# A change to a kernel

A Trainium2 kernel in raw Bass. Each change is traced through the code before it is run; then its result is given, and at the end why.

## The inputs

From the reference program:

~~~python
kernel_name = 'mk_macaron_d2_jaxref_r8_eb6f60'
~~~

The reference program's inputs, by name, type and shape:

~~~text
L0_attn_x: float32 [32, 256, 128]
L0_attn_splat_centers: float32 [16, 16, 8]
L0_attn_splat_deltas: float32 [16, 16, 8]
L0_attn_splat_log_scales: float32 [16, 16]
L0_attn_splat_log_amplitudes: float32 [16, 16]
L0_attn_movement_scale: float32 []
L0_attn_temperature: float32 []
L0_attn_qkv_w: float32 [384, 128]
L0_attn_out_w: float32 [128, 128]
L0_ffn_W1: float32 [128, 32]
L0_ffn_b1: float32 [32]
L0_ffn_W2: float32 [32, 8]
L0_ffn_b2: float32 [8]
L0_ffn_Wa: float32 [8, 128, 512]
L0_ffn_Wb: float32 [8, 512, 128]
L1_attn_W: float32 [128, 384]
L1_attn_b: float32 [384]
L1_ffn_Win: float32 [128, 64]
L1_ffn_bin_: float32 [64]
L1_ffn_W1: float32 [64, 16]
L1_ffn_b1: float32 [64, 16]
L1_ffn_W2: float32 [64, 16]
L1_ffn_b2: float32 [64]
L1_ffn_Wout: float32 [64, 128]
L1_ffn_bout: float32 [128]
~~~

## The kernel

This version passes the check below. Parts that the changes do not touch are left out, as marked.

~~~python
import math
from contextlib import ExitStack
import concourse.bass as bass
from concourse import mybir
F32 = mybir.dt.float32
F16 = mybir.dt.float16
BF16 = mybir.dt.bfloat16
I32 = mybir.dt.int32
U32 = mybir.dt.uint32
ALU = mybir.AluOpType
ACT = mybir.ActivationFunctionType
AX = mybir.AxisListType
P = 128
SAMPLES = 32
TOKENS = 256
TILES = TOKENS // P
EPS = 1e-5
ZONES, ZONE_HIDDEN, TOP_K, ROUTER_H = 8, 512, 3, 32
CHUNKS = ZONE_HIDDEN // P
# ... lines 20 to 23 left out
GROUP = 32
# ... lines 25 to 35 left out
QUARTER = SPLINES // 2
CHUNK_KNOTS = P // QUARTER
MASKED = -9000000000000000.0
# ... lines 39 to 44 stand in the diff
class Chain:
    def __init__(self, engine, semaphore, base=0):
        self.engine, self.semaphore, self.base, self.n = engine, semaphore, base, 0
    def __call__(self, instruction):
        self.n += 1
        instruction.then_inc(self.semaphore, 1)
        self.engine.wait_ge(self.semaphore, self.base + self.n)
def tile_of(x_res, sample, tile=None):
    if isinstance(sample, int):
        rows = x_res[:, TILES * sample:TILES * (sample + 1), :]
    else:
        rows = x_res[:, bass.ds(sample * TILES, TILES), :]
    return rows if tile is None else rows[:, tile, :]
class RowNorm:
    def __init__(self, nc, s, ctx, stage, buffers, depth=2):
        sb, sem = sb_maker(nc, ctx), sem_maker(nc, ctx, stage)
        self.nc, self.s = nc, s
        self.stats = sb(stage + "_stats", [P, TILES, 6], F32)
        self.moments = [sb(f"{stage}_moments{i}", [P, TILES, 2], F32) for i in range(depth)]
        self.shifted = sb(stage + "_shifted", [P, TILES], F32)
        self.rstd = [sb(f"{stage}_rstd{i}", [P, TILES], F32) for i in range(depth)]
        self.out = [sb(f"{stage}_normed{i}", [P, TILES, P], F32) for i in range(buffers)]
        self.stats_ready, self.moments_ready, self.shifted_ready, self.rstd_ready, self.ready = (
            sem(n) for n in ("stats_ready", "moments_ready", "shifted_ready", "rstd_ready", "norm_ready"))
    def statistics(self, dve, b, parity):
# ... lines 70 to 73 left out
        value = b + 1 if isinstance(b, int) else dve.to_reg(b + 1)
# ... lines 75 to 79 left out
    def power(self, pool, b, parity):
        pool.wait_ge(self.moments_ready, b + 1)
        wait(pool, self.rstd_ready, b)
        self.nc.gpsimd.tensor_tensor(self.shifted[:, :], self.moments[parity][:, :, 1], self.s.eps[:, 0:TILES],
                                     ALU.add).then_inc(self.shifted_ready, 1)
        pool.wait_ge(self.shifted_ready, b + 1)
        wait(pool, self.ready, b - 1)
        self.nc.gpsimd.tensor_tensor(self.rstd[parity][:, :], self.shifted[:, :], self.s.minus_half[:, 0:TILES],
                                     ALU.pow).then_inc(self.rstd_ready, 1)
    def powers(self, pool, after=None):
        def power(b, parity):
            self.power(pool, b, parity)
# ... lines 92 to 102 left out
    def apply(self, dve, b, parity, out):
        dve.wait_ge(self.rstd_ready, b + 1)
        for t in range(TILES):
            last = self.nc.vector.tensor_scalar(out[:, t, :], tile_of(self.s.x_res, b, t),
                                                self.moments[parity][:, t, 0:1], self.rstd[parity][:, t:t + 1],
                                                ALU.subtract, ALU.mult)
        last.then_inc(self.ready, 1)
class PairNorm:
    def __init__(self, nc, s, ctx, stage, buffers):
        sb, sem = sb_maker(nc, ctx), sem_maker(nc, ctx, stage)
        self.nc, self.s = nc, s
        self.stats = sb(stage + "_stats", [P, PAIR, 6], F32)
        self.moments = [sb(f"{stage}_moments{i}", [P, PAIR, 2], F32) for i in range(2)]
        self.shifted = sb(stage + "_shifted", [P, PAIR], F32)
        self.rstd = [sb(f"{stage}_rstd{i}", [P, PAIR], F32) for i in range(2)]
        self.out = [sb(f"{stage}_normed{i}", [P, PAIR, P], F32) for i in range(buffers)]
        self.stats_ready, self.moments_ready, self.shifted_ready, self.rstd_ready, self.ready = (
            sem(n) for n in ("stats_ready", "moments_ready", "shifted_ready", "rstd_ready", "norm_ready"))
# ... lines 121 to 125 left out
        value = p + 1 if isinstance(p, int) else dve.to_reg(p + 1)
# ... lines 127 to 131 left out
    def power(self, pool, p, parity):
        pool.wait_ge(self.moments_ready, p + 1)
        wait(pool, self.rstd_ready, p)
        self.nc.gpsimd.tensor_tensor(self.shifted[:, :], self.moments[parity][:, :, 1], self.s.eps[:, :],
                                     ALU.add).then_inc(self.shifted_ready, 1)
        pool.wait_ge(self.shifted_ready, p + 1)
        wait(pool, self.ready, p - 1)
        self.nc.gpsimd.tensor_tensor(self.rstd[parity][:, :], self.shifted[:, :], self.s.minus_half[:, :],
                                     ALU.pow).then_inc(self.rstd_ready, 1)
    def apply(self, dve, p, parity, out):
        dve.wait_ge(self.rstd_ready, p + 1)
        for t in range(PAIR):
            last = self.nc.vector.tensor_scalar(out[:, t, :], pair_of(self.s.x_res, p, t),
                                                self.moments[parity][:, t, 0:1], self.rstd[parity][:, t:t + 1],
                                                ALU.subtract, ALU.mult)
        last.then_inc(self.ready, 1)
def pair_of(x_res, p, tile=None):
    if isinstance(p, int):
        rows = x_res[:, PAIR * p:PAIR * (p + 1), :]
    else:
        rows = x_res[:, bass.ds(p * PAIR, PAIR), :]
# ... lines 153 to 158 left out
def sb_maker(nc, ctx):
    return lambda name, shape, dt: ctx.enter_context(nc.sbuf_tensor(name, shape, dt))
def ps_maker(nc, ctx):
    return lambda name, shape: ctx.enter_context(nc.psum_tensor(name, shape, F32))
SPENT = []
def sem_maker(nc, ctx, stage):
    def make(name):
        SPENT.append(nc.alloc_semaphore(f"{stage}_{name}"))
        return SPENT[-1]
    return make
# ... lines 169 to 172 left out
def load_and_constants(nc, s, a):
    with ExitStack() as ctx:
        sem = sem_maker(nc, ctx, "load")
# ... lines 176 to 200 left out
        for half in range(2):
# ... lines 202 to 217 left out
        with nc.Block() as block:
            @block.sync
            def _(sp):
                for dst, src in loads[:2]:
                    sp.dma_start(dst, src, allow_slow_non_contiguous=True).then_inc(loaded, 16)
                sp.dma_start(s.x_res[:, :, :],
                             a["L0_attn_x"].rearrange("b (t p) d -> p (b t) d", p=P)).then_inc(s.x_loaded, 16)
                for dst, src in loads[2::3]:
                    sp.dma_start(dst, src, allow_slow_non_contiguous=True).then_inc(loaded, 16)
                sp.wait_ge(loaded, 16 * (len(loads) - len(loads[4::3])))
                sp.wait_ge(loaded_by_pool, 16 * len(loads[4::3]))
            @block.scalar
            def _(act):
                for dst, src in loads[3::3]:
                    act.dma_start(dst, src, allow_slow_non_contiguous=True).then_inc(loaded, 16)
            @block.gpsimd
            def _(pool):
# ... lines 235 to 246 left out
            @block.vector
            def _(dve):
# ... lines 249 to 254 stand in the diff
                nc.vector.memset(s.ones16[:, :], 1.0)
                nc.vector.memset(s.zero_cols[:, :], 0.0)
                for quarter in (1, 3):
                    nc.vector.memset(s.spline_b2[quarter * QUARTER:(quarter + 1) * QUARTER, :], 0.0)
def prepare_zones(nc, s):
    with ExitStack() as ctx:
        sb, ps, sem = sb_maker(nc, ctx), ps_maker(nc, ctx), sem_maker(nc, ctx, "zonew")
        row_max = sb("zonew_row_max", [P, 2], F32)
        all_max = sb("zonew_all_max", [1, 2], F32)
        power = sb("zonew_power", [1, 2], F32)
        powers = sb("zonew_powers", [P, 2], F32)
# ... lines 266 to 268 left out
        maxima, turned, power_ready, spread_ready, links = (
            sem(n) for n in ("maxima", "turned", "power_ready", "spread_ready", "links"))
        with nc.Block() as block:
            @block.vector
            def _(dve):
# ... lines 274 to 278 left out
                dve.wait_ge(turned, 1)
# ... lines 280 to 298 left out
            def _(pe):
                pe.wait_ge(maxima, 1)
                for k in range(2):
                    last = nc.tensor.matmul(spread[0:1, k * P:(k + 1) * P], row_max[:, k:k + 1], s.ident32[:, :],
                                            start=True, stop=True)
                last.then_inc(turned, 1)
                pe.wait_ge(power_ready, 1)
                nc.tensor.matmul(spread[:, 0:2], s.ones_row[:, :], power[:, :],
                                 start=True, stop=True).then_inc(spread_ready, 1)
def prepare_splats(nc, s):
    with ExitStack() as ctx:
        sb, ps, sem = sb_maker(nc, ctx), ps_maker(nc, ctx), sem_maker(nc, ctx, "splatw")
# ... lines 311 to 326 left out
        turned = ps("splatw_turned", [P, 4 * P])
        consts = ps("splatw_consts", [P, 2, P])
        (transposed, act_done, temp_ready, links, wide_ready, consts_ready) = (
            sem(n) for n in ("transposed", "act_done", "temp_ready", "links", "wide_ready", "consts_ready"))
# ... lines 331 to 344 left out
            def _(act):
                nc.scalar.activation(scales[:, :], s.log_scales[:, :], ACT.Exp).then_inc(act_done, 1)
                nc.scalar.activation(sig[:, :], s.movement[:, :], ACT.Sigmoid).then_inc(act_done, 1)
                act.wait_ge(temp_ready, 1)
                nc.scalar.activation(log_temp[:, :], temp[:, :], ACT.Ln).then_inc(act_done, 1)
# ... lines 350 to 412 left out
def prepare_splines(nc, s):
    with ExitStack() as ctx:
        sb, ps, sem = sb_maker(nc, ctx), ps_maker(nc, ctx), sem_maker(nc, ctx, "splinew")
        own_spline = sb("splinew_own_spline", [P, QUARTER], F32)
        slot = sb("splinew_slot", [P, QUARTER], F32)
# ... lines 418 to 421 left out
        links, rows_ready, bias_ready = (sem(n) for n in ("links", "rows_ready", "bias_ready"))
        with nc.Block() as block:
            @block.vector
            def _(dve):
# ... lines 426 to 446 left out
            def _(sp):
                sp.wait_ge(s.x_loaded, 16)
            @block.tensor
            def _(pe):
                pe.wait_ge(rows_ready, 1)
                for quarter, kept in enumerate(((), (), (), (1, 3))):
# ... lines 453 to 455 left out
                                         start=(n == 0), stop=(n == len(kept) - 1))
                    if not kept:
# ... lines 458 to 523 stand in the diff
        best = sb(stage + "_best", [SAMPLES, 8], F32)
        best_at = sb(stage + "_best_at", [SAMPLES, 8], U32)
        column = sb(stage + "_column", [SAMPLES, 4], F32)
        zone_number = sb(stage + "_zone_number", [SAMPLES, TOP_K], F32)
# ... lines 528 to 546 stand in the diff
                                 start=False, stop=True).then_inc(logits_ready, 1)
                pe.wait_ge(chosen, 1)
                for k in range(TOP_K):
                    to = slice(k * SAMPLES, (k + 1) * SAMPLES)
                    nc.tensor.matmul(spread[:, to], weights[:, k, :], s.ident32[0:SAMPLES, 0:SAMPLES],
                                     start=True, stop=True)
                    last = nc.tensor.matmul(numbers[:, to], zone_number[:, k:k + 1],
                                            s.ident32[0:SAMPLES, 0:SAMPLES], start=True, stop=True)
# ... lines 555 to 560 stand in the diff
                act.wait_ge(max_ready, 1)
                nc.scalar.activation(probs[:, :], logits[:, :], ACT.Exp, bias=column[:, MAX:MAX + 1],
# ... lines 563 to 568 stand in the diff
                nc.vector.tensor_reduce(column[:, MAX:MAX + 1], logits[:, :], AX.X, ALU.max,
                                        negate=True).then_inc(max_ready, 1)
                dve.wait_ge(exp_ready, 1)
                link(nc.vector.reciprocal(column[:, INVERSE:INVERSE + 1], column[:, SUM:SUM + 1]))
                link(nc.vector.tensor_scalar(probs[:, :], probs[:, :], column[:, INVERSE:INVERSE + 1], None, ALU.mult))
# ... lines 574 to 578 left out
                nc.vector.tensor_scalar(weights[:, :, :], best[:, 0:TOP_K].unsqueeze(2).to_broadcast([SAMPLES, TOP_K, P]),
                                        column[:, INVERSE:INVERSE + 1], None, ALU.mult).then_inc(chosen, 1)
                dve.wait_ge(spread_ready, 1)
# ... lines 582 to 584 left out
                for digit, number, to in ((1, number_row[:, 1, :], SAMPLES), (2, number_row[:, 2, :], SAMPLES),
                                          (TOP_K, number_row[:, 0, 1:SAMPLES], SAMPLES - 1),
                                          (TOP_K + 1, number_row[:, 1, 1:SAMPLES], SAMPLES - 1)):
                    link(nc.vector.scalar_tensor_tensor(code[:, 0:to], number, float(ZONES ** digit), code[:, 0:to],
                                                        ALU.mult, ALU.add))
                nc.vector.tensor_copy(s.zone_code[:, :], code[:, :])
# ... lines 591 to 617 stand in the diff
                    last.then_inc(first, 1)
                def second_product(u, b, k, parity, zone):
                    pe.wait_ge(split, u + 1)
                    if k == 0:
                        wait(pe, added, b - 1)
# ... lines 623 to 631 left out
                def turn_back(b, parity):
                    pe.wait_ge(copied, b + 1)
                    for t in range(TILES):
# ... lines 635 to 683 stand in the diff
                    scale = s.unit_scale[:, bass.ds(b + k * SAMPLES, 1)]
                    nc.vector.tensor_scalar(hid_hi[k][:, :, :], hidden[k][:, :, :], scale, None,
                                            ALU.mult).then_inc(high, 1)
                    dve.wait_ge(high, u + 1)
                    nc.vector.scalar_tensor_tensor(hid_lo[k][:, :, :], hidden[k][:, :, :], scale,
# ... lines 689 to 718 stand in the diff
        linear = sb(stage + "_linear", [P, 2, TOKENS], F32)
        square = sb(stage + "_square", [P, 2, TOKENS], F32)
        queries, keys = ([sb(f"{stage}_{n}{i}", [P, FTILES, TOKENS], F32) for i in range(DEEP)]
# ... lines 722 to 731 left out
        (normt_done, linear_done, values_done, features_half, features_done, fill_done, negmax_turned, logits_done,
         mix_done, parts_turned, mixed_turned, out_done) = (
            sem(n) for n in ("normt_done", "linear_done", "values_done", "features_half", "features_done", "fill_done",
                             "negmax_turned", "logits_done", "mix_done", "parts_turned", "mixed_turned", "out_done"))
        normt_kept, linear_kept, queries_kept, keys_kept, exp_done, parts_kept, mixed_kept = (
            sem(n) for n in ("normt_kept", "linear_kept", "queries_kept", "keys_kept", "exp_done", "parts_kept",
                             "mixed_kept"))
        values_kept, max_done, shifted, shared, added, link_share = (
            sem(n) for n in ("values_kept", "max_done", "shifted", "shared", "added", "link_share"))
        squared, centered_ready = sem("squared"), sem("centered_ready")
        def misc_left(engine, of, user):
            slot, n = of - LEAD[user], ORDER.index(user)
            while True:
                slot, n = slot - (n == 0), (n - 1) % len(ORDER)
                name, of = ORDER[n], slot + LEAD[ORDER[n]]
# ... lines 747 to 750 left out
            semaphore, count = {"values": (values_kept, of + 1), "normed": (normt_kept, of + 1),
                                "linear": (linear_kept, of + 1), "parts1": (shared, 2 * of + 2),
                                "mixed": (mixed_kept, of + 1), "out": (added, of + 1),
                                "shift0": (shifted, 2 * of + 1), "parts0": (shared, 2 * of + 1),
# ... lines 755 to 765 stand in the diff
            return not isinstance(b, int) or 0 <= b + lead < SAMPLES
        def head_rows(g):
            return slice(GROUP * g, GROUP * (g + 1))
        with nc.Block() as block:
            @block.tensor
            def _(pe):
                def turn_norm(b):
                    pe.wait_ge(norm_ready, b + 1)
# ... lines 774 to 997 left out
            def _(dve):
                def statistics(b, at):
                    wait(dve, norm_ready, b - DEEP + 1)
                    norm.statistics(dve, b, at)
# ... lines 1002 to 1019 left out
                def share(b, half):
                    dve.wait_ge(parts_turned, 2 * b + half + 1)
                    link = Chain(dve, link_share, 2 * b + half)
                    parts = misc_ps[:, :].rearrange("p (k n c) -> p k n c", k=TILES, c=GROUP)
# ... lines 1024 to 1028 left out
                def add(b):
                    dve.wait_ge(out_done, b + 1)
                    rows = tile_of(s.x_res, b)
                    nc.vector.tensor_tensor(rows, rows, misc_ps[:, 0:TOKENS].rearrange("p (t d) -> p t d", t=TILES),
                                            ALU.add).then_inc(added, 1)
                def slot(b, at):
                    after = (at + 1) % DEEP
# ... lines 1036 to 1052 left out
                    if one:
                        shift(b + 1, after, 1)
                    if two:
                        maxima(b + 2, (1, 2))
                    if own:
# ... lines 1058 to 1063 stand in the diff
            @block.gpsimd
            def _(pool):
                def apply(b, at):
                    pool.wait_ge(norm.rstd_ready, b + 1)
                    wait(pool, norm_ready, b)
                    nc.gpsimd.tensor_tensor(centered[:, :, :], tile_of(s.x_res, b),
                                            norm.moments[at][:, :, 0:1].to_broadcast([P, TILES, P]),
                                            ALU.subtract).then_inc(centered_ready, 1)
                    pool.wait_ge(centered_ready, b + 1)
                    wait(pool, normt_done, b)
# ... lines 1074 to 1079 stand in the diff
                                            ALU.mult).then_inc(squared, 1)
                def slot(b, at):
                    if there(b, 2):
                        make_squares(b + 2)
# ... lines 1084 to 1089 stand in the diff
    WIDE = 2 * TOKENS
    ROUNDS = (((0, 0), (0, 1), (1, 0), (1, 1)), ((0, 2), (0, 3), (1, 2), (1, 3)))
    with ExitStack() as ctx:
        sb, ps, sem = sb_maker(nc, ctx), ps_maker(nc, ctx), sem_maker(nc, ctx, stage)
        norm = PairNorm(nc, s, ctx, stage, 2)
        normed, norm_ready = norm.out, norm.ready
# ... lines 1096 to 1099 left out
        turned = ps(stage + "_turned", [P, WIDE])
# ... lines 1101 to 1104 left out
        (turned_ready, normt_ready, inner_a_ready, inner_b_ready, inner_b_kept, bent_act, bent_dve, bent_pool,
         summed_ready, summed_kept, result_ready, biased, added, stored) = (
            sem(n) for n in ("turned_ready", "normt_ready", "inner_a_ready", "inner_b_ready", "inner_b_kept",
                             "bent_act", "bent_dve", "bent_pool", "summed_ready", "summed_kept", "result_ready",
                             "biased", "added", "stored"))
        with nc.Block() as block:
            def run(engine, *steps):
                ahead = max(lead for _, lead in steps)
                def turn(p, at):
                    for step, lead in steps:
                        if not isinstance(p, int) or 0 <= p + lead < PAIRS:
                            step(p + lead, (at + lead) % 2)
# ... lines 1117 to 1124 left out
            def _(dve):
                def statistics(p, parity):
                    norm.statistics(dve, p, parity)
                def apply(p, parity):
                    wait(dve, turned_ready, p - 1)
                    norm.apply(dve, p, parity, normed[parity])
# ... lines 1131 to 1141 left out
                def add(p, parity):
                    dve.wait_ge(result_ready, p + 1)
                    dve.wait_ge(biased, p + 1)
                    rows = pair_of(s.x_res, p)
                    nc.vector.tensor_tensor(rows, rows, result[parity][:, :].rearrange("p (t d) -> p t d", t=PAIR),
                                            ALU.add).then_inc(added, 1)
# ... lines 1148 to 1151 left out
                def power(p, parity):
                    norm.power(pool, p, parity)
# ... lines 1154 to 1233 left out
                def _(sp):
                    rows = out.rearrange("b (t p) d -> p (b t) d", p=P)
                    with sp.Fori(0, PAIRS, 1) as p:
                        sp.wait_ge(added, p + 1)
                        sp.dma_start(rows[:, bass.ds(p * PAIR, PAIR), :], pair_of(s.x_res, p)).then_inc(stored, 16)
                    sp.wait_ge(stored, 16 * PAIRS)
def causal_attention(nc, s, stage):
    BLOCKS = ((0, 0), (1, 0), (1, 1))
    V_BUFFERS = 4
    with ExitStack() as ctx:
        sb, ps, sem = sb_maker(nc, ctx), ps_maker(nc, ctx), sem_maker(nc, ctx, stage)
        norm = RowNorm(nc, s, ctx, stage, 2)
        normed, norm_ready = norm.out, norm.ready
# ... lines 1247 to 1262 left out
            sem(n) for n in ("turned", "normt_ready", "qk_done", "v_done", "qk_ready", "v_ready",
                             "scores_done", "max_ready", "exp_done", "probst_done", "probst_ready",
                             "result_done", "added", "link_sum"))
        SPANS = (slice(0, P), slice(P, 3 * P))
        DIAGONAL = (slice(0, P), slice(2 * P, 3 * P))
        with nc.Block() as block:
            def run(engine, *steps):
                ahead = max(lead for _, lead in steps)
                def turn(b, at):
                    for step, lead in steps:
                        if not isinstance(b, int) or 0 <= b + lead < SAMPLES:
                            step(b + lead, (at + lead) % 2, (at + lead) % V_BUFFERS)
# ... lines 1275 to 1283 left out
                def statistics(b, parity, buf):
                    norm.statistics(dve, b, parity)
                def apply(b, parity, buf):
                    wait(dve, turned, b - 1)
                    norm.apply(dve, b, parity, normed[parity])
# ... lines 1289 to 1313 left out
            def _(pool):
                norm.powers(pool)
# ... lines 1316 to 1363 left out
            def _(act):
# ... lines 1365 to 1377 left out
                def scores(b, parity, buf):
                    act.wait_ge(max_ready, b + 1)
                    wait(act, probst_done, b - 1)
                    for t in range(TILES):
                        last = nc.scalar.activation(probs[parity][:, SPANS[t]], scores_ps[parity][:, SPANS[t]], ACT.Exp,
                                                    bias=neg_max[parity][:, t:t + 1],
                                                    accum_out=sums[parity][:, t:t + 1])
                    last.then_inc(exp_done, 1)
                def keep_probs(b, parity, buf):
                    act.wait_ge(probst_done, b + 1)
                    wait(act, result_done, b - 1)
                    nc.scalar.activation(probs_t[parity][:, :], probst_ps[:, 0:3 * P],
                                         ACT.Copy).then_inc(probst_ready, 1)
                run(act, (keep_normed, 4), (keep_probs, 0), (scores, 1), (projections, 3))
def build(nc, a, out):
    with ExitStack() as ctx:
        sb = sb_maker(nc, ctx)
# ... lines 1395 to 1403 stand in the diff
        s.row_index = sb("row_index", [P, 1], I32)
        s.ones_row = sb("ones_row", [1, P], F32)
        s.eps = sb("eps", [P, PAIR], F32)
        s.minus_half = sb("minus_half", [P, PAIR], F32)
        s.wa_hi, s.wa_lo, s.wb_hi, s.wb_lo = (
            sb(name, [P, ZONES * ZONE_HIDDEN], F16) for name in ("wa_hi", "wa_lo", "wb_hi", "wb_lo"))
        s.router_w1 = sb("router_w1", [P, ROUTER_H], F32)
# ... lines 1411 to 1438 left out
        with ExitStack() as setup:
# ... lines 1440 to 1454 left out
            s.bout_row = st("bout_row", [1, P], F32)
            load_and_constants(nc, s, a)
# ... lines 1457 to 1468 stand in the diff
        splines(nc, s, "spline_a")
        causal_attention(nc, s, "causal")
# ... lines 1471 to 1492 left out
~~~

## The check

Each version is built for the chip and then run in the instruction-level simulator with its race detector on. The run must end, and the outputs must be finite and agree with the reference within bounds. A version can fail by a data race, a semaphore race, a deadlock, NaN or inf, wrong values, a read of memory that it has not written, or a refusal by the build. The simulator fills memory that was never written with NaN and refuses most reads of bytes that still belong to an earlier tile.

## Change 1, to the kernel above

~~~diff
--- before.py
+++ after.py
@@ -39,6 +39,13 @@
 def wait(engine, semaphore, value):
     if isinstance(value, int) and value <= 0:
         return
+    engine.wait_ge(semaphore, value)
+def settle(engine, semaphore, value):
+    if isinstance(value, int):
+        wait(engine, semaphore, value)
+        return
+    value = engine.to_reg(value)
+    engine.wait_ge(semaphore, 1)
     engine.wait_ge(semaphore, value)
 def pairs(engine, first, end):
     return engine.Fori(first, end - 1, 2)
@@ -249,6 +256,8 @@
                 nc.vector.memset(s.ones_row[:, :], 1.0)
                 nc.vector.memset(s.eps[:, :], EPS)
                 nc.vector.memset(s.minus_half[:, :], -0.5)
+                nc.vector.memset(s.half[:, :], 0.5)
+                nc.vector.memset(s.minus_ones[:, :], -1.0)
                 nc.vector.memset(s.neg_max[:, :, :, :], 0.0)
                 nc.vector.memset(s.values[:, :, :, :, 0:SUM_COLUMN + 1], 1.0)
                 nc.vector.memset(s.values[:, :, :, :, SUM_COLUMN + 1:GROUP], 0.0)
@@ -458,66 +467,42 @@
                         nc.tensor.matmul(out, s.zero_cols[:, :], s.relu_bias[:, 0, 0:1], start=True, stop=True)
                 nc.tensor.matmul(out_bias[:, :], s.ones_row[:, :], half_row[:, :],
                                  start=True, stop=True).then_inc(bias_ready, 1)
-def zone_norm(nc, s, stage):
+class Moments:
+    def __init__(self, nc, s, ctx, stage, samples):
+        sb, sem = sb_maker(nc, ctx), sem_maker(nc, ctx, stage)
+        self.nc, self.s, self.tiles = nc, s, TILES * samples
+        self.stats = [sb(f"{stage}_zone_stats{i}", [P, self.tiles, 6], F32) for i in range(2)]
+        self.moments = [sb(f"{stage}_zone_moments{i}", [P, self.tiles, 2], F32) for i in range(2)]
+        self.shifted = sb(stage + "_zone_shifted", [P, self.tiles], F32)
+        self.stats_ready, self.moments_ready, self.mean_ready, self.shifted_ready, self.rstd_ready = (
+            sem("zone_" + n) for n in ("stats_ready", "moments_ready", "mean_ready", "shifted_ready", "rstd_ready"))
+    def statistics(self, dve, n):
+        rows = self.s.x_res[:, n * self.tiles:(n + 1) * self.tiles, :]
+        for t in range(self.tiles):
+            last = self.nc.vector.bn_stats(self.stats[n % 2][:, t, :], rows[:, t, :])
+        last.then_inc(self.stats_ready, 1)
+        dve.wait_ge(self.stats_ready, n + 1)
+        wait(dve, self.rstd_ready, n - 1)
+        for t in range(self.tiles):
+            last = self.nc.vector.bn_aggr(self.moments[n % 2][:, t, :], self.stats[n % 2][:, t, :])
+        last.then_inc(self.moments_ready, 1)
+    def power(self, pool, n):
+        nc, s = self.nc, self.s
+        columns = slice(n * self.tiles, (n + 1) * self.tiles)
+        pool.wait_ge(self.moments_ready, n + 1)
+        wait(pool, self.rstd_ready, n)
+        nc.gpsimd.tensor_copy(s.mean[:, columns], self.moments[n % 2][:, :, 0])
+        nc.gpsimd.tensor_tensor(self.shifted[:, :], self.moments[n % 2][:, :, 1],
+                                s.eps[:, 0:1].to_broadcast([P, self.tiles]), ALU.add).then_inc(self.shifted_ready, 1)
+        pool.wait_ge(self.shifted_ready, n + 1)
+        nc.gpsimd.tensor_tensor(s.rstd[:, columns], self.shifted[:, :],
+                                s.minus_half[:, 0:1].to_broadcast([P, self.tiles]),
+                                ALU.pow).then_inc(self.rstd_ready, 1)
+def route(nc, s, stage, few=0):
     with ExitStack() as ctx:
         sb, ps, sem = sb_maker(nc, ctx), ps_maker(nc, ctx), sem_maker(nc, ctx, stage)
-        norm = RowNorm(nc, s, ctx, stage, 2)
-        normed, norm_ready = norm.out, norm.ready
-        turned = [ps(f"{stage}_turned{i}", [P, 512]) for i in range(2)]
-        turned_ready, high_ready, parts_ready = (
-            sem(n) for n in ("turned_ready", "high_ready", "parts_ready"))
-        with nc.Block() as block:
-            @block.vector
-            def _(dve):
-                def apply(b, parity):
-                    wait(dve, turned_ready, b - 1)
-                    norm.apply(dve, b, parity, normed[parity])
-                    dve.wait_ge(norm_ready, b + 1)
-                    rows = tile_of(s.x_res, b)
-                    nc.vector.scalar_tensor_tensor(rows, normed[parity][:, :, :], 0.5, rows, ALU.mult, ALU.add)
-                def low(b, parity):
-                    dve.wait_ge(high_ready, b + 1)
-                    nc.vector.tensor_tensor(s.norm_lo[:, bass.ds(b, 1), :], turned[parity][:, 0:TOKENS],
-                                            s.norm_hi[:, bass.ds(b, 1), :], ALU.subtract).then_inc(parts_ready, 1)
-                norm.statistics(dve, 0, 0)
-                norm.statistics(dve, 1, 1)
-                apply(0, 0)
-                with pairs(dve, 1, SAMPLES - 1) as i:
-                    for step, parity in ((0, 1), (1, 0)):
-                        norm.statistics(dve, i + step + 1, 1 - parity)
-                        apply(i + step, parity)
-                        low(i + step - 1, 1 - parity)
-                apply(SAMPLES - 1, 1)
-                low(SAMPLES - 2, 0)
-                low(SAMPLES - 1, 1)
-            @block.gpsimd
-            def _(pool):
-                norm.powers(pool)
-            @block.tensor
-            def _(pe):
-                def transpose(b, parity):
-                    pe.wait_ge(norm_ready, b + 1)
-                    wait(pe, parts_ready, b - 1)
-                    for t in range(TILES):
-                        last = nc.tensor.transpose(turned[parity][:, t * P:(t + 1) * P],
-                                                   normed[parity][:, t, :], s.ident32[:, :])
-                    last.then_inc(turned_ready, 1)
-                transpose(0, 0)
-                transpose(1, 1)
-                with pairs(pe, 2, SAMPLES) as i:
-                    for parity in range(2):
-                        transpose(i + parity, parity)
-            @block.scalar
-            def _(act):
-                with pairs(act, 0, SAMPLES) as i:
-                    for parity in range(2):
-                        b = i + parity
-                        act.wait_ge(turned_ready, b + 1)
-                        nc.scalar.activation(s.norm_hi[:, bass.ds(b, 1), :], turned[parity][:, 0:TOKENS], ACT.Copy,
-                                             accum_out=s.pooled[:, bass.ds(b, 1)]).then_inc(high_ready, 1)
-def route(nc, s, stage):
-    with ExitStack() as ctx:
-        sb, ps, sem = sb_maker(nc, ctx), ps_maker(nc, ctx), sem_maker(nc, ctx, stage)
+        mean_rstd = sb(stage + "_mean_rstd", [P, SAMPLES * TILES], F32)
+        pooled = sb(stage + "_pooled", [P, 2, SAMPLES], F32)
         hidden = sb(stage + "_hidden", [ROUTER_H, SAMPLES], F32)
         logits = sb(stage + "_logits", [SAMPLES, ZONES], F32)
         probs = sb(stage + "_probs", [SAMPLES, ZONES], F32)
@@ -528,19 +513,44 @@
         weights = sb(stage + "_weights", [SAMPLES, TOP_K, P], F32)
         number_row = sb(stage + "_number_row", [1, TOP_K, SAMPLES], F32)
         code = sb(stage + "_code", [1, SAMPLES], F32)
+        pooled_ps = ps(stage + "_pooled_ps", [P, 2, SAMPLES])
         hidden_ps = ps(stage + "_hidden_ps", [ROUTER_H, SAMPLES])
         logits_ps = ps(stage + "_logits_ps", [SAMPLES, ZONES])
         spread = ps(stage + "_spread", [P, UNITS])
         numbers = ps(stage + "_numbers", [1, UNITS])
-        hidden_in, hidden_ready, logits_ready, max_ready, exp_ready, chosen, spread_ready, links = (
-            sem(n) for n in ("hidden_in", "hidden_ready", "logits_ready", "max_ready", "exp_ready", "chosen",
-                             "spread_ready", "links"))
+        (products_ready, pooled_in, pooled_ready, hidden_in, hidden_ready, logits_ready, max_ready, exp_ready, chosen,
+         spread_ready, links) = (
+            sem(n) for n in ("products_ready", "pooled_in", "pooled_ready", "hidden_in", "hidden_ready", "logits_ready",
+                             "max_ready", "exp_ready", "chosen", "spread_ready", "links"))
+        moments = Moments(nc, s, ctx, stage, few) if few else None
+        parts = SAMPLES // few if few else 1
         MAX, SUM, TOP_SUM, INVERSE = range(4)
         with nc.Block() as block:
+            @block.gpsimd
+            def _(pool):
+                for n in range(parts if few else 0):
+                    moments.power(pool, n)
             @block.tensor
             def _(pe):
-                nc.tensor.matmul(hidden_ps[:, :], s.router_w1[:, :], s.pooled[:, :],
-                                 start=True, stop=True).then_inc(hidden_in, 1)
+                for n in range(parts):
+                    if few:
+                        pe.wait_ge(moments.rstd_ready, n + 1)
+                    for b in range(n * SAMPLES // parts, (n + 1) * SAMPLES // parts):
+                        for t in range(TILES):
+                            row = TILES * b + t
+                            nc.tensor.matmul(pooled_ps[:, 0, b:b + 1], s.x_res[:, row, :], s.rstd[:, row:row + 1],
+                                             start=(t == 0), stop=(t == TILES - 1))
+                pe.wait_ge(products_ready, 1)
+                for t in range(TILES):
+                    last = nc.tensor.matmul(pooled_ps[:, 1, :], s.minus_ones[:, :],
+                                            mean_rstd[:, :].rearrange("p (b t) -> p t b", t=TILES)[:, t, :],
+                                            start=(t == 0), stop=(t == TILES - 1))
+                last.then_inc(pooled_in, 1)
+                pe.wait_ge(pooled_ready, 1)
+                for n in range(2):
+                    last = nc.tensor.matmul(hidden_ps[:, :], s.router_w1[:, :], pooled[:, n, :],
+                                            start=(n == 0), stop=(n == 1))
+                last.then_inc(hidden_in, 1)
                 pe.wait_ge(hidden_ready, 1)
                 nc.tensor.matmul(logits_ps[:, :], hidden[:, :], s.router_w2[:, :], start=True, stop=False)
                 nc.tensor.matmul(logits_ps[:, :], s.ones_row[:, 0:SAMPLES], s.router_b2[:, :],
@@ -555,6 +565,8 @@
                 last.then_inc(spread_ready, 1)
             @block.scalar
             def _(act):
+                act.wait_ge(pooled_in, 1)
+                nc.scalar.activation(pooled[:, :, :], pooled_ps[:, :, :], ACT.Copy).then_inc(pooled_ready, 1)
                 act.wait_ge(hidden_in, 1)
                 nc.scalar.activation(hidden[:, :], hidden_ps[:, :], ACT.Tanh, bias=s.router_b1[:, :],
                                      scale=1.0 / TOKENS).then_inc(hidden_ready, 1)
@@ -563,6 +575,12 @@
                                      accum_out=column[:, SUM:SUM + 1]).then_inc(exp_ready, 1)
             @block.vector
             def _(dve):
+                for n in range(parts if few else 0):
+                    moments.statistics(dve, n)
+                if few:
+                    dve.wait_ge(moments.rstd_ready, parts)
+                nc.vector.tensor_tensor(mean_rstd[:, :], s.mean[:, :], s.rstd[:, :],
+                                        ALU.mult).then_inc(products_ready, 1)
                 link = Chain(dve, links)
                 dve.wait_ge(logits_ready, 1)
                 link(nc.vector.tensor_copy(logits[:, :], logits_ps[:, :]))
@@ -591,27 +609,72 @@
 def zones(nc, s, stage):
     with ExitStack() as ctx:
         sb, ps, sem = sb_maker(nc, ctx), ps_maker(nc, ctx), sem_maker(nc, ctx, stage)
+        centered = sb(stage + "_centered", [P, TILES, P], F32)
+        normed = [sb(f"{stage}_normed{i}", [P, TILES, P], F32) for i in range(2)]
+        half = sb(stage + "_half", [P, TILES, P], F32)
+        norm_hi = [sb(f"{stage}_norm_hi{i}", [P, TOKENS], F16) for i in range(2)]
+        norm_lo = [sb(f"{stage}_norm_lo{i}", [P, TOKENS], F16) for i in range(2)]
         hidden = [sb(f"{stage}_hidden{i}", [P, CHUNKS, TOKENS], F32) for i in range(TOP_K)]
         hid_hi = [sb(f"{stage}_hid_hi{i}", [P, CHUNKS, TOKENS], F16) for i in range(TOP_K)]
         hid_lo = [sb(f"{stage}_hid_lo{i}", [P, CHUNKS, TOKENS], F16) for i in range(TOP_K)]
         result = [sb(f"{stage}_result{i}", [P, TOKENS], F32) for i in range(2)]
-        hidden_ps = [ps(f"{stage}_hidden_ps{i}", [P, CHUNKS, TOKENS]) for i in range(TOP_K)]
+        turned = [ps(f"{stage}_turned{i}", [P, TOKENS]) for i in range(2)]
+        hidden_ps = [ps(f"{stage}_hidden_ps{i}", [P, CHUNKS, TOKENS]) for i in range(2)]
         result_ps = [ps(f"{stage}_result_ps{i}", [P, 2, TOKENS]) for i in range(2)]
+        centered_ready, norm_ready, half_ready, x_ready, norm_turned, norm_high, norm_parts = (
+            sem(n) for n in ("centered_ready", "norm_ready", "half_ready", "x_ready", "norm_turned", "norm_high",
+                             "norm_parts"))
         first, gelu_done, split, high, second, copied, turned_ready, added = (
             sem(n) for n in ("first", "gelu_done", "split", "high", "second", "copied", "turned_ready", "added"))
+        LOOP_END = SAMPLES - 3
         with nc.Block() as block:
+            @block.gpsimd
+            def _(pool):
+                def norm(b, parity):
+                    rows = tile_of(s.x_res, b)
+                    columns = bass.ds(b * TILES, TILES)
+                    settle(pool, norm_ready, b)
+                    nc.gpsimd.tensor_tensor(centered[:, :, :], rows,
+                                            s.mean[:, columns].unsqueeze(2).to_broadcast([P, TILES, P]),
+                                            ALU.subtract).then_inc(centered_ready, 1)
+                    settle(pool, centered_ready, b + 1)
+                    settle(pool, norm_turned, b - 1)
+                    nc.gpsimd.tensor_tensor(normed[parity][:, :, :], centered[:, :, :],
+                                            s.rstd[:, columns].unsqueeze(2).to_broadcast([P, TILES, P]),
+                                            ALU.mult).then_inc(norm_ready, 1)
+                    pool.wait_ge(norm_ready, b + 1)
+                    wait(pool, x_ready, b)
+                    nc.gpsimd.tensor_tensor(half[:, :, :], normed[parity][:, :, :],
+                                            s.half[:, 0:1].unsqueeze(2).to_broadcast([P, TILES, P]),
+                                            ALU.mult).then_inc(half_ready, 1)
+                    settle(pool, half_ready, b + 1)
+                    nc.gpsimd.tensor_tensor(rows, rows, half[:, :, :], ALU.add).then_inc(x_ready, 1)
+                norm(0, 0)
+                norm(1, 1)
+                with pairs(pool, 2, SAMPLES) as i:
+                    for parity in range(2):
+                        norm(i + parity, parity)
             @block.tensor
             def _(pe):
                 def zones_of(b):
                     code = pe.value_load(s.zone_code[0:1, bass.ds(b, 1)], min_val=0,
                                          max_val=ZONES ** (TOP_K + 2) - 1)
                     return [(code // ZONES ** k) % ZONES for k in range(TOP_K + 2)]
-                def first_product(u, b, zone, k):
-                    wait(pe, gelu_done, u - TOP_K + 1)
-                    x_hi, x_lo = s.norm_hi[:, bass.ds(b, 1), :], s.norm_lo[:, bass.ds(b, 1), :]
+                def turn(b, parity):
+                    pe.wait_ge(norm_ready, b + 1)
+                    wait(pe, norm_parts, b - 1)
+                    for t in range(TILES):
+                        last = nc.tensor.transpose(turned[parity][:, t * P:(t + 1) * P], normed[parity][:, t, :],
+                                                   s.ident32[:, :])
+                    last.then_inc(norm_turned, 1)
+                def first_product(u, b, zone, k, of, to):
+                    wait(pe, gelu_done, u - 1)
+                    if k == 0:
+                        pe.wait_ge(norm_parts, b + 1)
+                    x_hi, x_lo = norm_hi[of][:, :], norm_lo[of][:, :]
                     for c in range(CHUNKS):
                         at = bass.ds(zone * ZONE_HIDDEN + c * P, P)
-                        out = hidden_ps[k][:, c, :]
+                        out = hidden_ps[to][:, c, :]
                         nc.tensor.matmul(out, s.wa_hi[:, at], x_hi, start=True, stop=False)
                         nc.tensor.matmul(out, s.wa_hi[:, at], x_lo, start=False, stop=False)
                         last = nc.tensor.matmul(out, s.wa_lo[:, at], x_hi, start=False, stop=True)
@@ -635,49 +698,69 @@
                         last = nc.tensor.transpose(result_ps[parity][:, 1, t * P:(t + 1) * P],
                                                    result[parity][:, t * P:(t + 1) * P], s.ident32[:, :])
                     last.then_inc(turned_ready, 1)
-                def sample(b, parity, is_first=False, is_last=False):
+                def sample(b, parity, is_first=False, is_last=False, turns=True):
                     chosen = zones_of(b)
                     for k in range(TOP_K):
                         u = TOP_K * b + k
                         if not (is_last and k > 0):
-                            first_product(u + 2, b if k == 0 else b + 1, chosen[k + 2], (k + 2) % TOP_K)
+                            first_product(u + 2, b if k == 0 else b + 1, chosen[k + 2], (k + 2) % TOP_K,
+                                          parity if k == 0 else 1 - parity, (parity + k) % 2)
                         second_product(u, b, k, parity, chosen[k])
+                        if k == 0 and turns:
+                            turn(b + 2, parity)
                         if k == 1 and not is_first:
                             turn_back(b - 1, 1 - parity)
                 start_zones = zones_of(0)
+                turn(0, 0)
+                turn(1, 1)
                 for k in range(2):
-                    first_product(k, 0, start_zones[k], k)
+                    first_product(k, 0, start_zones[k], k, 0, k)
                 sample(0, 0, is_first=True)
-                with pairs(pe, 1, SAMPLES - 1) as i:
+                with pairs(pe, 1, LOOP_END) as i:
                     sample(i, 1)
                     sample(i + 1, 0)
-                sample(SAMPLES - 1, 1, is_last=True)
+                sample(SAMPLES - 3, 1)
+                sample(SAMPLES - 2, 0, turns=False)
+                sample(SAMPLES - 1, 1, is_last=True, turns=False)
                 turn_back(SAMPLES - 1, 1)
             @block.scalar
             def _(act):
-                def gelu(u, k):
+                def keep_high(b, parity):
+                    act.wait_ge(norm_turned, b + 1)
+                    nc.scalar.activation(norm_hi[parity][:, :], turned[parity][:, :], ACT.Copy).then_inc(norm_high, 1)
+                def gelu(u, k, of):
                     act.wait_ge(first, u + 1)
                     wait(act, split, u - TOP_K + 1)
-                    nc.scalar.activation(hidden[k][:, :, :], hidden_ps[k][:, :, :], ACT.Gelu_apprx_tanh,
+                    nc.scalar.activation(hidden[k][:, :, :], hidden_ps[of][:, :, :], ACT.Gelu_apprx_tanh,
                                          scale=s.gelu_scale[:, :]).then_inc(gelu_done, 1)
                 def copy_result(b, parity):
                     act.wait_ge(second, TOP_K * (b + 1))
                     wait(act, turned_ready, b - 1)
                     nc.scalar.activation(result[parity][:, :], result_ps[parity][:, 0, :], ACT.Copy,
                                          scale=s.zone_out_scale[:, :]).then_inc(copied, 1)
-                def sample(b, parity, is_first=False):
+                def sample(b, parity, is_first=False, turns=True):
                     for k in range(TOP_K):
-                        gelu(TOP_K * b + k, k)
+                        gelu(TOP_K * b + k, k, (parity + k) % 2)
                         if k == 1 and not is_first:
                             copy_result(b - 1, 1 - parity)
+                    if turns:
+                        keep_high(b + 2, parity)
+                keep_high(0, 0)
+                keep_high(1, 1)
                 sample(0, 0, is_first=True)
                 sample(1, 1)
-                with pairs(act, 2, SAMPLES) as i:
+                with pairs(act, 2, SAMPLES - 2) as i:
                     sample(i, 0)
                     sample(i + 1, 1)
+                sample(SAMPLES - 2, 0, turns=False)
+                sample(SAMPLES - 1, 1, turns=False)
                 copy_result(SAMPLES - 1, 1)
             @block.vector
             def _(dve):
+                def keep_low(b, parity):
+                    dve.wait_ge(norm_high, b + 1)
+                    nc.vector.tensor_tensor(norm_lo[parity][:, :], turned[parity][:, :], norm_hi[parity][:, :],
+                                            ALU.subtract).then_inc(norm_parts, 1)
                 def split_unit(u, b, k):
                     dve.wait_ge(gelu_done, u + 1)
                     wait(dve, second, u - TOP_K + 1)
@@ -689,30 +772,38 @@
                                                    hid_hi[k][:, :, :], ALU.mult, ALU.subtract).then_inc(split, 1)
                 def add(b, parity):
                     dve.wait_ge(turned_ready, b + 1)
+                    dve.wait_ge(x_ready, b + 1)
                     rows = tile_of(s.x_res, b)
                     nc.vector.tensor_tensor(rows, rows,
                                             result_ps[parity][:, 1, :].rearrange("p (t d) -> p t d", t=TILES),
                                             ALU.add).then_inc(added, 1)
-                def sample(b, parity, is_first=False):
+                def sample(b, parity, is_first=False, turns=True):
                     for k in range(TOP_K):
                         split_unit(TOP_K * b + k, b, k)
-                        if k == 2 and not is_first:
-                            add(b - 1, 1 - parity)
+                    if turns:
+                        keep_low(b + 2, parity)
+                    if not is_first:
+                        add(b - 1, 1 - parity)
+                keep_low(0, 0)
+                keep_low(1, 1)
                 sample(0, 0, is_first=True)
-                with pairs(dve, 1, SAMPLES - 1) as i:
+                with pairs(dve, 1, LOOP_END) as i:
                     sample(i, 1)
                     sample(i + 1, 0)
-                sample(SAMPLES - 1, 1)
+                sample(SAMPLES - 3, 1)
+                sample(SAMPLES - 2, 0, turns=False)
+                sample(SAMPLES - 1, 1, turns=False)
                 add(SAMPLES - 1, 1)
 def splat_attention(nc, s, stage):
     DEEP = 3
     MISC = (("linear", 2), ("out", -2), ("values", 1), ("parts1", -1), ("mixed", -1), ("shift0", 1), ("shift1", 1),
             ("parts0", 0), ("normed", 3))
-    FIRST, LAST = -4, 2
+    FIRST, LOOP, LAST = -4, 5, 2
     LEAD, ORDER = dict(MISC), [name for name, _ in MISC]
     with ExitStack() as ctx:
         sb, ps, sem = sb_maker(nc, ctx), ps_maker(nc, ctx), sem_maker(nc, ctx, stage)
         norm = RowNorm(nc, s, ctx, stage, 1, DEEP)
+        ended = RowNorm(nc, s, ctx, stage + "_ended", 0, DEEP)
         normed, norm_ready = norm.out[0], norm.ready
         centered = sb(stage + "_centered", [P, TILES, P], F32)
         normed_t = [sb(f"{stage}_normed_t{i}", [P, TOKENS], F32) for i in range(DEEP)]
@@ -755,11 +846,11 @@
                                 "shift1": (shifted, 2 * of + 2)}[name]
             engine.wait_ge(semaphore, count)
         def run(engine, slot):
-            for b in range(FIRST, LAST):
+            for b in range(FIRST, LOOP):
                 slot(b, b % DEEP)
-            with engine.Fori(LAST, SAMPLES - 6 - (DEEP - 1), DEEP) as i:
+            with engine.Fori(LOOP, SAMPLES - 6 - (DEEP - 1), DEEP) as i:
                 for n in range(DEEP):
-                    slot(i + n, (LAST + n) % DEEP)
+                    slot(i + n, (LOOP + n) % DEEP)
             for b in range(SAMPLES - 6, SAMPLES + LAST):
                 slot(b, b % DEEP)
         def there(b, lead):
@@ -1058,6 +1149,10 @@
                         share(b, 0)
                     if there(b, 4):
                         statistics(b + 4, after)
+                    if there(b, -2):
+                        settle(dve, added, b - 1)
+                        settle(dve, ended.ready, b - 1 - DEEP)
+                        ended.statistics(dve, b - 2, after)
                     if two:
                         maxima(b + 2, (3,))
                 run(dve, slot)
@@ -1074,6 +1169,11 @@
                     nc.gpsimd.tensor_tensor(normed[:, :, :], centered[:, :, :],
                                             norm.rstd[at][:, :].unsqueeze(2).to_broadcast([P, TILES, P]),
                                             ALU.mult).then_inc(norm_ready, 1)
+                def keep_moments(b, at):
+                    columns = slice(TILES * b, TILES * (b + 1)) if isinstance(b, int) else bass.ds(b * TILES, TILES)
+                    settle(pool, ended.rstd_ready, b + 1)
+                    nc.gpsimd.tensor_copy(s.mean[:, columns], ended.moments[at][:, :, 0])
+                    nc.gpsimd.tensor_copy(s.rstd[:, columns], ended.rstd[at][:, :]).then_inc(ended.ready, 1)
                 def make_squares(b):
                     pool.wait_ge(linear_kept, b + 1)
                     nc.gpsimd.tensor_tensor(square[:, :, :], linear[:, :, :], linear[:, :, :],
@@ -1084,6 +1184,9 @@
                     if there(b, 3):
                         norm.power(pool, b + 3, at)
                         apply(b + 3, at)
+                    if there(b, -2):
+                        ended.power(pool, b - 2, (at + 1) % DEEP)
+                        keep_moments(b - 2, (at + 1) % DEEP)
                 run(pool, slot)
 def splines(nc, s, stage, out=None):
     PAIRS = SAMPLES // 2
@@ -1395,9 +1498,10 @@
         s = Store()
         s.x_loaded = ctx.enter_context(nc.semaphore("x_loaded"))
         s.x_res = sb("x_res", [P, SAMPLES * TILES, P], F32)
-        s.norm_hi = sb("norm_hi", [P, SAMPLES, TOKENS], F16)
-        s.norm_lo = sb("norm_lo", [P, SAMPLES, TOKENS], F16)
-        s.pooled = sb("pooled", [P, SAMPLES], F32)
+        s.mean = sb("mean", [P, SAMPLES * TILES], F32)
+        s.rstd = sb("rstd", [P, SAMPLES * TILES], F32)
+        s.half = sb("half", [P, 1], F32)
+        s.minus_ones = sb("minus_ones", [P, P], F32)
         s.ident32 = sb("ident32", [P, P], F32)
         s.ident16 = sb("ident16", [P, P], F16)
         s.causal = sb("causal", [P, P], BF16)
@@ -1457,12 +1561,10 @@
             prepare_zones(nc, s)
             prepare_splats(nc, s)
             prepare_splines(nc, s)
-        zone_norm(nc, s, "norm_a")
-        route(nc, s, "route_a")
+        route(nc, s, "route_a", few=8)
         zones(nc, s, "zones_a")
         recycle(nc)
         splat_attention(nc, s, "splat")
-        zone_norm(nc, s, "norm_b")
         route(nc, s, "route_b")
         zones(nc, s, "zones_b")
         recycle(nc)
~~~

### Trace

1. Hunks in order.
 - `settle` is added. It waits for at least 1, then for the value held in a register.
 - `s.half` and `s.minus_ones` memsets are added on VectorE.
 - `zone_norm` is replaced by `Moments`: stats and moments double buffered, `shifted` single, five semaphores.
 - `route` gains `few`, `pooled_ps`, `mean_rstd`, `pooled` and three semaphores.
 - `zones` normalises inside: GpSimd `norm`, PE `turn`, ScalarE `keep_high`, VectorE `keep_low`. `hidden_ps` falls from three buffers to two, and `turned` x2 is new.
 - Splat gains `ended`, `keep_moments` and `LOOP = 5`.
 - The store loses `norm_hi`, `norm_lo` and `pooled`, and gains `mean` and `rstd`. `build` drops two `zone_norm` calls.

2. Space. PSUM in `zones`: `hidden_ps` is 4*256*4 = 4 KiB, so two of them take 4 banks. `result_ps` is 2 KiB x 2, which is 2 banks. `turned` is 1 KiB x 2, at most 2 banks even if each is padded. The total is 8 at most, so it fits. SBUF loses 32 KiB of fp16 stores and gains about 6 KiB in `zones` plus small columns.

3. `Moments` with few=8: parts 4, tiles 16, columns 0:16 up to 48:64. For n=2, VectorE rewrites `stats[0]`, last read by its own `bn_aggr` of n=0, behind its own wait `stats_ready` >= 2 at n=1. Before writing `moments[0]` it waits `rstd_ready` >= 1, and pool part 0 posts that after both its reads of `moments[0]`. `shifted` is rewritten at n after `rstd_ready` >= n. `s.mean` is copied with no increment of its own. Is it covered? The later pool increments of the same part follow it in each core's FIFO, and VectorE waits `rstd_ready` >= 4 before `mean_rstd`. Covered.

4. Pooling arithmetic. `x_res[:, row, :]` transposed times `rstd[:, row]` gives the sum over tokens of x*rstd for each feature. `minus_ones` against `mean_rstd` viewed as t,b gives minus the sum of mean*rstd on all 128 features. `router_w1` then sums both planes, and the scale 1/TOKENS stays in Tanh. That equals the pooled norm. All operands are fp32, and a step of 2 fp32 is legal.

5. Written bits in `pooled_ps`: column b starts at t=0 and closes at t=1 before column b+1 starts, and plane 1 opens only after all of plane 0. The Trainium skill on PSUM says a starting matmul clears bits, not data, so finished columns survive. ScalarE reads after `pooled_in`, and PE waits `pooled_ready` before its next write. Even if the small tensors share a bank, the chain is serial.

6. Pool in `zones`, b=0: waits of value 0 return. `centered`, then `centered_ready` >= 1, `normed[0]`, `norm_ready` >= 1, `half`, `half_ready` >= 1, then `rows += half` gives `x_ready` 1. At b=2: `norm_ready` >= 2 protects `centered`; `norm_turned` >= 1 protects `normed[0]` from PE; `x_ready` >= 2 protects `half`. At b=31 the values are 31, 30 and 31. The old value of `rows` is read into `centered` before the write, behind `centered_ready`. VectorE's `add` now waits `x_ready` >= b+1, so the two read-modify-writes of `rows` are ordered. No PSUM operand appears on GpSimd.

7. PE unit parity: unit 3b+k sits in `hidden_ps[(b+k)%2]`, which is unit number modulo 2, and unit u+2 shares it. `first_product(u)` waits `gelu_done` >= u-1, meaning unit u-2 was consumed. `gelu` uses the same index. Unit 0: buffer 0; unit 1: buffer 1; unit 3 (b=1,k=0): buffer 1. Consistent.

8. Could `norm_hi[parity]` be overwritten while in use? `keep_high(b+2)` waits `norm_turned` >= b+3, posted by `turn(b+2)`. That comes in sample b after `first_product(3b+2)`, the last reader of sample b, and the skill states matmuls complete in program order. `turn(b+2)` also waits `norm_parts` >= b+1, so `keep_low(b)` has finished with `turned[parity]` and `norm_hi`. `norm_lo` follows `norm_high`. Closed.

9. If both 1 KiB `turned` tensors lie in one bank, is there a collision? In steady state `second_product(3b)` waits `split` >= 3b+1, and VectorE issues that after `keep_low(b+1)`, so the other half is idle when `turn(b+2)` writes. In the prologue `turn(1, 1)` waits only `norm_ready` >= 2, while `keep_high(0)` and `keep_low(0)` may read `turned[0]`. GpSimd must first run the half, add, centre and scale for sample 1, several large instructions, but no semaphore orders them. Whether the raw allocator gives each tensor its own bank is not visible. This remains a residual risk.

10. Progress in `zones`. `keep_high(b+2)` at the end of ScalarE sample b needs `turn(b+2)`, issued in PE sample b at k=0. That needs `split` >= 3b+1 from VectorE sample b and `added` >= b-1 from VectorE sample b-1. `first_product(3b+4)` needs `gelu_done` >= 3b+3, which ScalarE reaches before `keep_high(b+2)`. `add(b-1)` needs `turn_back(b-1)` at PE k=1, which needs ScalarE's copy after gelu k=1. No cycle.

11. Trips: PE and VectorE `pairs(1, 29)` covers 1 to 28, then 29, 30, 31; `turn` runs to 31 at b=29. ScalarE covers 0, 1, 2 to 29, 30, 31. Parities 1, 0, 1 match.

12. Splat loop: -4 to 4, then 5, 8 up to 23 (slots 5 to 25), then 26 to 33. `ended` handles n = b-2 = 0 to 31. `after` is (b+1)%3 = n%3. VectorE waits `added` >= b-1 for sample n, and `ended.ready` >= n-2 for the moments of n-3. `keep_moments` waits `rstd_ready` >= n+1 and posts `ready` after both copies. The exact place of `add` in the VectorE slot is left out.

13. Could pool stall splat? In slot b it issues `make_squares(b+2)` and `apply(b+3)` before waiting for moments of b-2. VectorE's `statistics(b+4)` needs `norm_ready` >= b+2, from pool slot b-2. No printed wait leads back to pool slot b+1. `route_b` with few=0 then reads `mean` and `rstd`, written for all 64 columns, of the final `x_res`.

14. Forecast: no certain fault. The riskiest new accesses are the in-place GpSimd update of `x_res` against VectorE's add, closed by `dve.wait_ge(x_ready, b + 1)`, and the prologue reads of `turned`, which rest on bank placement. A pass is expected.

Verdict before the run: it passes the check (chance of passing: 74 in 100).

### Result

The version passed the check. It also gave the right result on a Trainium2 chip.

## Why change 1 passed

A near version failed with a data race:

~~~text
RaceCondition: Single-core race (core 0)
WRITE(splat_ended_moments0) without proper synchronization with prior op READ(splat_ended_moments0) which is Pool instruction #462, but this WRITE is only synchronized with Pool instructions through #461.
Prior Instruction I-8035 :  PL TensorTensor wait:S[splat_ended_rstd_ready]>=27 out=[dt.float32@splat_ended_shifted_set:[[2, 128], [1, 2]]] in=[dt.float32@splat_ended_moments0_set+1:[[4, 128], [2, 2]], dt.float32@eps_set:[[4, 128], [1, 2]]] op=AluOpType.add  update:S[splat_ended_shifted_ready]++1
[cut]
~~~

From that version to this one:

~~~diff
--- before.py
+++ after.py
@@ -1152,4 +1152,5 @@
                     if there(b, -2):
                         settle(dve, added, b - 1)
+                        settle(dve, ended.ready, b - 1 - DEEP)
                         ended.statistics(dve, b - 2, after)
                     if two:
~~~

The easiest place to break is the reuse of `ended.moments` in the last splat slots. VectorE writes sample n = b-2 into slot n modulo 3, whose previous user is sample n-3. `settle(dve, ended.ready, b - 1 - DEEP)` asks for n-2 increments, so samples 0 to n-3 are finished; `keep_moments` posts `ended.ready` after both copies.

The near version lacks only that line. Its message pairs the Pool add waiting for `splat_ended_rstd_ready` >= 27, which is `ended.power` of sample 27, with a write of `moments0`. The write is likely sample 30, at b = 32.

In steady state `wait(dve, norm_ready, b - DEEP + 1)`, reached through `statistics(b + 4, after)`, happens to cover sample n-3. That call ends after b = 27. Sample 27 is handled in Pool slot 29, after `make_squares(31)`, the last square and likely instruction #461. Later Pool work is all `ended`, and among the printed VectorE waits only the restored one covers it.

The rule, from the message and the code: inside a Block, another engine's rewrite of a buffer must wait for a signal posted once its last read is complete.

The trace in hindsight. The forecast was right. Step 12 decided the case: `ended.ready` >= n-2 guards the moments of sample n-3, which is the line the near version lacks. Step 14 ranked the `x_res` update as riskiest; that access is closed by `x_ready`, but the near run shows the tail of `ended` as another narrow place. Step 9's doubt about `turned` in the prologue rested on unseen bank placement; the simulator reported no conflict, and the chip run was right. Step 12 noted that the place of `add` is left out; the result raises no fault there.

To carry over. When a new stage rotates buffers inside an existing pipeline, check the slots after the older stages stop issuing: a wait belonging to them may have ordered the reuse only by accident, so look for a signal posted after the new stage's own last read.
